# A change to a kernel

A Trainium2 kernel in Tile. Each change is traced through the code before it is run; then its result is given, and at the end why.

## The inputs

From the reference program:

~~~python
kernel_name = 'mk_sandwich_d1_jaxref_r2_48c96b'
~~~

The reference program's inputs, by name, type and shape:

~~~text
L0_attn_r: float32 [8, 2048, 512]
L0_attn_B_re: float32 [64]
L0_attn_B_im: float32 [64]
L0_attn_C_re: float32 [512, 64]
L0_attn_C_im: float32 [512, 64]
L0_attn_P_re: float32 [64]
L0_attn_P_im: float32 [64]
L0_attn_Q_re: float32 [64]
L0_attn_Q_im: float32 [64]
L0_attn_diag_re: float32 [64]
L0_attn_diag_im: float32 [64]
L0_attn_step: float32 [1]
L0_attn_D: float32 [1]
L0_ffn_wf: float32 [512, 512]
L0_ffn_uf: float32 [512, 512]
L0_ffn_bf: float32 [512]
L0_ffn_wi: float32 [512, 512]
L0_ffn_ui: float32 [512, 512]
L0_ffn_bi: float32 [512]
L0_ffn_wc: float32 [512, 512]
L0_ffn_uc: float32 [512, 512]
L0_ffn_bc: float32 [512]
L0_ffn_wo: float32 [512, 512]
L0_ffn_uo: float32 [512, 512]
L0_ffn_bo: float32 [512]
L0_ffn_in_c: float32 [512]
~~~

## The kernel

This version passes the check below. Parts that the changes do not touch are left out, as marked.

~~~python
import math
from contextlib import ExitStack
import numpy as np
import concourse.bass as bass
import concourse.tile as tile
from concourse import mybir
from concourse._compat import with_exitstack
F16 = mybir.dt.float16
F32 = mybir.dt.float32
I32 = mybir.dt.int32
AF = mybir.ActivationFunctionType
ALU = mybir.AluOpType
AX = mybir.AxisListType
PSUM = bass.MemoryType.PSUM
DRAM = bass.MemoryType.DRAM
P = 128
L = 2048
H = 512
NB = 8
NS = 64
NJ = L // P
G = 32
NG = H // G
GB = G * NB
HS = 16
EPS = 1e-5
SC = 32.0
SW = 64.0
# ... lines 29 to 36 stand in the diff
@with_exitstack
def s4_gated_block(ctx, tc, a, dbg=None):
    nc = tc.nc
    V, S, T, Q = nc.vector, nc.scalar, nc.tensor, nc.gpsimd
    dma = nc.sync.dma_start
    const = ctx.enter_context(tc.tile_pool(name="const", bufs=1))
    dram = ctx.enter_context(tc.tile_pool(name="dram", bufs=1, space=DRAM))
# ... lines 44 to 49 stand in the diff
    jmat = cst[:, P : 2 * P]
    ccos = cst[:, 2 * P : 2 * P + NJ]
    csin = cst[:, 2 * P + NJ : 2 * P + 2 * NJ]
    cnco = cst[:, 2 * P + 2 * NJ : 2 * P + 3 * NJ]
    sg = cst[:, 2 * P + 3 * NJ : 2 * P + 3 * NJ + 1]
    nsg = cst[:, 2 * P + 3 * NJ + 1 : 2 * P + 3 * NJ + 2]
    kctx = ExitStack()
    kp = kctx.enter_context(tc.tile_pool(name="kp", bufs=1))
    pcol = kp.tile([P, 10], F32, name="pcol")
    dma(out=pcol, in_=a["pcol"])
    def col(i):
        return pcol[:, i : i + 1]
    at16 = kp.tile([P, 2, P], F16, name="at16")
    bm16 = kp.tile([P, 2, P], F16, name="bm16")
    aps = kp.tile([P, LEV + 1, 2, P], F16, name="aps")
    ch16 = kp.tile([P, 2, H], F16, name="ch16")
    unsc = const.tile([P, 1], F32, name="unsc")
    def split(hi, lo, src):
        S.activation(hi, src, AF.Copy)
        V.tensor_tensor(lo, src, hi, ALU.subtract)
    nhalf = const.tile([P, NB], F32, name="nhalf")
    V.memset(nhalf, -0.5)
    mu1 = kp.tile([P, NJ, NB], F32, name="mu1")
    rs1 = kp.tile([P, NJ, NB], F32, name="rs1")
    cb = kctx.enter_context(tc.tile_pool(name="cb", bufs=2))
    ectx, mctx, rctx, pctx = ExitStack(), ExitStack(), ExitStack(), ExitStack()
    ce = ectx.enter_context(tc.tile_pool(name="ce", bufs=1))
    cm = mctx.enter_context(tc.tile_pool(name="cm", bufs=1))
    cr = rctx.enter_context(tc.tile_pool(name="cr", bufs=2))
    xp = pctx.enter_context(tc.tile_pool(name="xs", bufs=2, side="right"))
    pm_ = kctx.enter_context(tc.tile_pool(name="pm", bufs=2, space=PSUM))
    with ExitStack() as sctx:
        sp = sctx.enter_context(tc.tile_pool(name="setup", bufs=1, side="right"))
        ps = sctx.enter_context(tc.tile_pool(name="setup_ps", bufs=2, space=PSUM))
        lamb = sp.tile([P, 2 * NS], F32, name="lamb")
        dma(out=lamb, in_=a["lamb"])
        prow = sp.tile([2, 3, 2, NS], F32, name="prow")
        dma(out=prow, in_=a["prow"])
        sg2 = sp.tile([2, 2], F32, name="sg2")
        dma(out=sg2, in_=a["sg2"])
        NQ = NJ
        dri = cb.tile([P, 2, NQ, NS], F32, name="dri", tag="m", bufs=4)
        ck = cb.tile([P, 3, H], F32, name="ck", tag="t0", bufs=3)
        craw, cs, kk = ck[:, 0], ck[:, 1], ck[:, 2]
# ... lines 94 to 101 left out
        hs = sp.tile([P, 1], F32, name="hs")
# ... lines 103 to 123 left out
        wc = sp.tile([P, 4], F32, name="wc")
        tw = sp.tile([P, 1], F32, name="tw")
        sb2 = sp.tile([P, 1], F32, name="sb2")
        for i, (x1, x2) in enumerate(((B1, B2), (P1, P2))):
# ... lines 128 to 185 left out
        psw = ps.tile([P, P], F32, name="pt")
        for c in range(2):
            T.matmul(psw[:, 0:4], lhsT=s8[:, c].rearrange("p d n -> p (d n)"), rhs=ident[0:8, 4 * c : 4 * c + 4], start=(c == 0), stop=(c == 1))
        cf = sp.tile([P, 4], F32, name="cf")
# ... lines 190 to 198 left out
        pq = sp.tile([2, 2, 2, NS], F32, name="pq")
# ... lines 200 to 248 left out
        T.matmul(pe, lhsT=av.rearrange("p c n -> p (c n)"), rhs=bv.rearrange("p c n -> p (c n)"), start=True, stop=True)
        pt = ps.tile([P, P], F32, name="pt")
        T.matmul(pt, lhsT=bv.rearrange("p c n -> p (c n)"), rhs=av.rearrange("p c n -> p (c n)"), start=True, stop=True)
# ... lines 252 to 266 left out
        for lv in range(1, LEV + 1):
            pe = ps.tile([P, P], F32, name="pe")
            T.matmul(pe, lhsT=atr, rhs=e, start=True, stop=True)
            pt = ps.tile([P, P], F32, name="pt")
            T.matmul(pt, lhsT=e, rhs=atr, start=True, stop=True)
            e2, etr2, atr2 = et("e"), et("etr"), sq16[:, lv]
            V.tensor_tensor(e2, pe, e, ALU.add)
            V.tensor_tensor(etr2, pt, etr, ALU.add)
            V.tensor_tensor(atr2, etr2, ident, ALU.add)
            e, etr, atr = e2, etr2, atr2
            double_v(lv - 1, atrs[-1])
            atrs.append(atr)
            keep_a(lv, e)
        split(at16[:, 0, :], at16[:, 1, :], atr)
# ... lines 281 to 288 left out
        pm = ps.tile([P, P], F32, name="pt")
        T.transpose(pm[0:1, :], mxx, ident)
# ... lines 291 to 294 left out
        pm2 = ps.tile([P, P], F32, name="pe")
        T.matmul(pm2[:, 0:1], lhsT=orow, rhs=mrow[:, 0:1], start=True, stop=True)
# ... lines 297 to 300 left out
        V.tensor_scalar(svi, mall.bitcast(I32), -1.0, float(253 << 23), ALU.mult, ALU.add)
        sv = svi.bitcast(F32)
        V.tensor_scalar(unsc, mall, 2.0 / SC, None, ALU.mult)
        vs = sq16[:, LEV + 2]
        V.tensor_scalar(vs, vv, sv, None, ALU.mult)
        pb = ps.tile([P, P], F32, name="pt")
        T.transpose(pb, vs, ident)
        split(bm16[:, 0, :], bm16[:, 1, :], pb)
        V.tensor_scalar(cs, craw, nsg, SC, ALU.mult, ALU.mult)
        split(ch16[:, 0, :], ch16[:, 1, :], cs)
        pkk = ps.tile([P, H], F32, name="ptr")
        T.matmul(pkk, lhsT=vs, rhs=cs, start=True, stop=True)
        V.tensor_copy(kk, pkk)
        dsc = sp.tile([P, 1], F32, name="dsc")
        V.tensor_scalar(dsc, col(DD), sv, SC, ALU.mult, ALU.mult)
        V.tensor_scalar(kk[0:1, :], kk[0:1, :], dsc[0:1], None, ALU.add)
# ... lines 317 to 347 stand in the diff
    with ExitStack() as cctx:
        px = cctx.enter_context(tc.tile_pool(name="px", bufs=3, space=PSUM, reuse_waits="tile"))
        py = cctx.enter_context(tc.tile_pool(name="py", bufs=3, space=PSUM, reuse_waits="tile"))
        us, xs_, ms, t0s, xgs, pxs, pys, ys = ({} for _ in range(8))
        def stats(j):
            HB, nd = NB // 2, ND[j]
            mv = xp.tile([P, NB, 2], F32, name="mv")
            sm = xp.tile([P, 3, NB], F32, name="sm")
            ve = xp.tile([P, NB], F32, name="ve")
            st = xp.tile([P, NB, 6], F32, name="st")
            xh = []
            for i in range(2):
                tag = ("y", "xg", "y", "xg", "u2")[(2 * j + i) % 5]
                xh.append((cr if tag == "xg" else ce if tag == "u2" else cb).tile([P, HB, H], F32, name="xs", tag=tag, bufs=1 if tag == "u2" else 2))
                dma(out=xh[i], in_=a["rr"][j, :, i * HB : (i + 1) * HB])
            row = lambda b: xh[b // HB][:, b % HB, :]
            for b in range(nd):
                V.bn_stats(st[:, b, :], row(b))
                V.bn_aggr(mv[:, b, :], st[:, b, :])
            na = NB - nd
            for b in range(na):
                jk = xp.tile([P, H], F16, name="jk", bufs=1)
                S.activation(jk, row(nd + b), AF.Copy, accum_out=sm[:, 0, b : b + 1])
            S.mul(sm[:, 1, 0:na], sm[:, 0, 0:na], -1.0 / H)
            for b in range(na):
                jk = xp.tile([P, H], F16, name="jk", bufs=1)
                S.activation(jk, row(nd + b), AF.Square, bias=sm[:, 1, b : b + 1], accum_out=sm[:, 2, b : b + 1])
            Q.tensor_scalar(ve[:, 0:nd], mv[:, 0:nd, 1], EPS, None, ALU.add)
            Q.tensor_scalar(ve[:, nd:], sm[:, 2, 0:na], 1.0 / H, EPS, ALU.mult, ALU.add)
            Q.tensor_tensor(rs1[:, j, :], ve, nhalf, ALU.pow)
            Q.tensor_copy(mu1[:, j, 0:nd], mv[:, 0:nd, 0])
            Q.tensor_scalar(mu1[:, j, nd:], sm[:, 1, 0:na], -1.0, None, ALU.mult)
            xc = xp.tile([P, 2 * G, NB], F32, name="xc")
            for i in range(2):
                bs = slice(i * HB, (i + 1) * HB)
                Q.tensor_tensor(xc[:, :, bs].rearrange("p h b -> p b h"), xh[i][:, :, 0 : 2 * G], mu1[:, j, bs, None].to_broadcast([P, HB, 2 * G]), ALU.subtract)
            V.tensor_tensor(xc, xc, rs1[:, j, None, :].to_broadcast([P, 2 * G, NB]), ALU.mult)
            for g in range(2):
                xv = xc[:, g * G : (g + 1) * G]
                S.activation(us[g][:, j, 0], xv, AF.Copy)
                Q.tensor_tensor(us[g][:, j, 1], xv, us[g][:, j, 0], ALU.subtract)
        def load_x(g):
            us[g] = (cb, cr, ce)[g % 3].tile([P, NJ, 2, G, NB], F16, name="u", tag=f"u{g % 3}", bufs=1)
            for jq in range(NJ // JQ):
# ... lines 392 to 419 left out
        def chain_lo(g, j):
            x, pxt = xs_[g], pxs.pop((g, j))
            if j:
                T.matmul(pxt, lhsT=at16[:, 0, :], rhs=x[:, j - 1, 1, :], start=False, stop=True)
            split(x[:, j, 0, :], x[:, j, 1, :], pxt)
# ... lines 425 to 427 left out
        def load_taps(g):
            for sl in (2 * g, 2 * g + 1):
                t0 = cb.tile([P, 2, P, HS], F16, name="t0", bufs=3)
                base = kpad[:, sl, 1 : P + 1, :]
                tap = bass.AP(base.tensor, base.offset, [[HS, P], [2 * P * H, 2], [1, P * HS]])
                dma(out=t0.rearrange("p i t h -> p i (t h)"), in_=tap)
                t0s[sl] = t0
                m = cb.tile([P, 2, P, HS], F16, name="m", bufs=4)
                Q.tensor_copy(m[:, :, 0:4, :], mb[:, :, :, sl * HS : (sl + 1) * HS])
                ms[sl] = m
        def tap_step(sl, lv, k):
            m, n = ms[sl], 1 << lv
            kw = min(n, 512 // HS)
            pmt = pm_.tile([P, 512], F32, name="pmt")
            pv = pmt[:, 0 : kw * HS]
            mm3(pv, lambda i: aps[:, lv, i, :], lambda i: m[:, i, k : k + kw, :].rearrange("p k h -> p (k h)"))
            split(m[:, 0, n + k : n + k + kw, :].rearrange("p k h -> p (k h)"),
                  m[:, 1, n + k : n + k + kw, :].rearrange("p k h -> p (k h)"), pv)
        def tap_steps(g):
            steps = [(lv, k) for lv in range(2, LEV) for k in range(0, 1 << lv, min(1 << lv, 512 // HS))]
            return [(sl, lv, k) for lv, k in steps for sl in (2 * g, 2 * g + 1)]
        def conv_mm(g, hg):
            u, x = us[g], xs_[g]
            if hg % 4 == 0:
                pys[g] = py.tile([P, 4, NJ * NB], F32, name="pyt")
            sl, hm = 2 * g + hg // HS, hg % HS
            t0, m = t0s[sl], ms[sl]
            o = pys[g][:, hg % 4, :]
            mm3(o, lambda i: t0[:, i, :, hm], lambda i: u[:, :, i, hg, :], stop=False)
            mm3(o[:, NB:], lambda i: m[:, i, :, hm], lambda i: x[:, :, i, hg * NB : (hg + 1) * NB], start=False)
        def conv_out(g, c4):
            h4 = c4 * 4 % HS
            if h4 == 0:
                ys[g] = cb.tile([P, NJ * NB, HS], F32, name="y")
            y = ys[g]
            S.activation(y[:, :, h4 : h4 + 4], pys[g].rearrange("p h c -> p c h"), AF.Gelu, scale=unsc)
# ... lines 464 to 469 stand in the diff
            for j0, j1, hn in ((0, JF, HS), (JF, NJ, 4)):
                n = j1 - j0
                for sl in (2 * g, 2 * g + 1):
                    t0, m = t0s[sl], ms[sl]
                    if j0 == 0:
                        yt[sl] = cb.tile([P, NJ * NB, HS], F32, name="y")
                    y = yt[sl][:, j0 * NB : j1 * NB]
                    for h0 in range(0, HS, hn):
                        pyt = py.tile([P, hn, n * NB], F32, name="pyt")
                        for hm in range(h0, h0 + hn):
                            hg = sl % 2 * HS + hm
                            o, c = pyt[:, hm - h0], NB if j0 == 0 else 0
                            mm3(o, lambda i: t0[:, i, :, hm], lambda i: u[:, j0:j1, i, hg, :], stop=False)
                            mm3(o[:, c:], lambda i: m[:, i, :, hm],
                                lambda i: x[:, max(j0 - 1, 0) : j1 - 1, i, hg * NB : (hg + 1) * NB], start=False)
                        S.activation(y[:, :, h0 : h0 + hn], pyt.rearrange("p h c -> p c h"), AF.Gelu, scale=unsc)
# ... lines 486 to 493 stand in the diff
            lv, src = ((0, None), (0, 0), (1, 0), (1, 1))[k]
            mm3(pmt, lambda i: aps[:, lv, i, :], lambda i: ch16[:, i, :] if src is None else mb[:, i, src, :])
            split(mb[:, 0, k, :], mb[:, 1, k, :], pmt)
        for g in range(2):
            us[g] = (cb, cr, ce)[g % 3].tile([P, NJ, 2, G, NB], F16, name="u", tag=f"u{g % 3}", bufs=1)
        for j in range(NJ):
            stats(j)
            for g in range(2):
                if j < NJ - 1:
                    chain_in(g, j)
                    chain_step(g, j)
        for g in range(2):
            load_taps(g)
# ... lines 507 to 545 stand in the diff
                    load_x(g + 2)
                if not nxt:
                    conv_last(g)
# ... lines 549 to 557 stand in the diff
                        d = ND1 if g == 1 else 0
                        while norms and s_ >= d and (s_ == NJ - 1 or len(norms) > 4 + 2 * NJ * (NJ - 1 - s_) // (NJ - d)):
                            norm_x(g + 2, *norms.pop(0))
                    conv_mm(g, 2 * s_)
                    if ahead and s_ < NJ - 1:
                        chain_hi(g + 1, s_)
                    conv_mm(g, 2 * s_ + 1)
                    if ahead and s_ < NJ - 1:
                        chain_lo(g + 1, s_)
                    if ahead and 1 <= s_ <= 12:
# ... lines 568 to 751 stand in the diff
        th = np.pi * (np.arange(L).reshape(P, NJ)) / L
        c = np.cos(th)
        c.reshape(-1)[L // 2] = 0.0
        s = np.sin(th)
        eye = np.eye(P)
        jm = np.zeros((P, P))
        jm[:NS, NS:] = -np.eye(NS)
        jm[NS:, :NS] = np.eye(NS)
        sgn = np.concatenate([-np.ones(NS), np.ones(NS)])[:, None]
        _CONSTS["consts"] = np.concatenate([eye, jm, c, s, -c, sgn, -sgn], axis=1).astype(np.float32)
        _CONSTS["sg2"] = np.array([[1.0, 0.0], [-1.0, 0.0]], np.float32)
    return _CONSTS
def _arrays(d):
    g = lambda n: np.asarray(d[n], dtype=np.float32)
    a = dict(_constants())
    dup = lambda v: np.concatenate([v, v])
    pair = lambda u, v: np.concatenate([u, v])
    qr, qi = g("L0_attn_Q_re"), g("L0_attn_Q_im")
    br, bi = g("L0_attn_B_re"), g("L0_attn_B_im")
    pr, pi = g("L0_attn_P_re"), g("L0_attn_P_im")
    lr, li = g("L0_attn_diag_re"), g("L0_attn_diag_im")
    a["pcol"] = np.stack(
        [dup(qr), dup(qi), pair(br, bi), pair(bi, br), pair(pr, pi), pair(pi, pr), dup(lr), dup(li),
         np.broadcast_to(g("L0_attn_step"), (P,)), np.broadcast_to(g("L0_attn_D"), (P,))], axis=1)
    a["lamb"] = np.broadcast_to(pair(lr, li), (P, 2 * NS))
    a["prow"] = np.stack([np.stack([np.stack([pr, pi]), np.stack([qr, qi]), np.stack([lr, li])]),
                          np.stack([np.stack([pi, pr]), np.stack([qi, qr]), np.stack([lr, li])])])
    a["ct"] = np.concatenate([g("L0_attn_C_re").T, g("L0_attn_C_im").T], axis=0)
    r = g("L0_attn_r").reshape(NB, NJ, P, NG, G)
    a["xr"] = r[:, :, ::-1].transpose(1, 2, 3, 4, 0)
    a["rr"] = g("L0_attn_r").reshape(NB, NJ, P, H)[:, :, ::-1].transpose(1, 2, 0, 3)
# ... lines 783 to 788 stand in the diff
def kernel(**inputs):
    import concourse.bacc as bacc
    from concourse.bass_utils import run_bass_kernel_spmd
    nc = bacc.Bacc("TRN2", target_bir_lowering=False, num_devices=1)
    arrays = {f"in_{k}": v for k, v in _arrays(inputs).items()}
    a = {k[3:]: nc.dram_tensor(k, v.shape, mybir.dt.from_np(v.dtype), kind="ExternalInput").ap() for k, v in arrays.items()}
    a["out"] = nc.dram_tensor("out", (NJ, P, NB, H), F32, kind="ExternalOutput").ap()
    with tile.TileContext(nc, **TCKW) as tc:
        s4_gated_block(tc, a)
    r = run_bass_kernel_spmd(nc, [arrays], core_ids=[0])
    return np.ascontiguousarray(r.results[0]["out"].transpose(2, 0, 1, 3)).reshape(NB, L, H)
~~~

## The check

Each version is built for the chip and then run in the instruction-level simulator with its race detector on. The run must end, and the outputs must be finite and agree with the reference within bounds. A version can fail by a data race, a semaphore race, a deadlock, NaN or inf, wrong values, a read of memory that it has not written, or a refusal by the build. The simulator fills memory that was never written with NaN and refuses most reads of bytes that still belong to an earlier tile. Tile gives a tile its slot at its first write; tiles of one tag take their slots in the order in which the code first writes them, while other ready work may be reordered; a deadlock over slots is found when the kernel is built.

## Change 1, to the kernel above

~~~diff
--- before.py
+++ after.py
@@ -29,8 +29,15 @@
 LEV = 7
 TCKW = dict(schedule_with_timeline_sim=True)
 KT = H // P
-WS = (1, 4, 6, 8, 10, 11, 13, 14)
-JF = 2
+JF = 4
+QC = 4
+BP = 2 * P
+NQB = NJ // QC
+FA11, FA12, FN22, FS1, FS2, FS3, FS4 = range(7)
+FB11, FB22, FB21, FT1, FT3, FT2, FT4 = range(7)
+UX, UY, UV, UZ = range(4)
+FIRST = (((FA11, FB11, UX), (FS2, FT2, UY)), ((FS1, FT1, UV), (FS3, FT3, UZ)))
+THEN = ((FA12, FB21, UX), (FN22, FT4, UZ), (FS4, FB22, UV))
 ND1 = 3
 ND = (2, 2, 3, 3, 3, 3) + (5,) * 10
 QRE, QIM, B1, B2, P1, P2, LRE, LIM, STEP, DD = range(10)
@@ -44,6 +51,10 @@
     kpad = dram.tile([2, H // HS, 2 * P, HS], F16, name="kpad")
     y_d = dram.tile([NJ, P, H // HS, NB, HS], F32, name="y_d")
     x1_d = dram.tile([NJ, P, NB, H], F32, name="x1_d")
+    z_d = dram.tile([NJ, P, NB, H], F32, name="z_d")
+    u_d = dram.tile([NJ, P, H], F32, name="u_d")
+    wf_d = dram.tile([7, P, 2, 7, 2, BP], F16, name="wf_d")
+    uo_d = dram.tile([KT, P, 2, H], F16, name="uo_d")
     cst = const.tile([P, 2 * P + 3 * NJ + 2], F32, name="cst")
     dma(out=cst, in_=a["consts"])
     ident = cst[:, 0:P]
@@ -317,31 +328,63 @@
         split(kh[:, 0, :], kh[:, 1, :], kk)
         for hl in range(2):
             dma(out=kpad[hl, :, P : 2 * P].rearrange("g t h -> t g h"), in_=kh[:, hl, :].rearrange("p (g h) -> p g h", h=HS))
-    WORDER = (0, 1, 2, 4, 5, 6, 3, 7)
-    wts, wls, wpool = {}, {}, {}
-    def open_weights(n, bufs):
-        wpool[n] = ctx.enter_context(tc.tile_pool(name=f"fw{n}", bufs=bufs, side="right", reuse_waits="tile"))
-    def weight_load(w, k, n):
-        wls[w, k] = wpool[n].tile([P, 2, H], F32, name="wl")
-        d = dma(out=wls[w, k], in_=a["wt"][w, k : k + 2].rearrange("k p m -> p k m"))
-        if w in WORDER[6:]:
-            tc.keep_in_program_order(d)
-    def weight_split(w, k, n):
-        if w not in wts:
-            i = WORDER.index(w)
-            wts[w] = wpool[0 if i < 2 else 1 if i < 6 else 3].tile([P, 2, KT, H], F16, name=f"w{w}", bufs=1)
-        hi, lo, wl = wts[w][:, 0, k : k + 2], wts[w][:, 1, k : k + 2], wls.pop((w, k))
-        S.activation(hi, wl, AF.Copy, scale=SW)
-        V.scalar_tensor_tensor(lo, wl, SW, hi, ALU.mult, ALU.subtract)
+    WORDER = (0, 1, 2, 4, 5, 6, 3)
+    wjob = {}
+    def weight_pieces(w, i):
+        sc = SW if w in (0, 1, 2, 3) else SW / 2
+        def halves(dst, src, scale):
+            S.activation(dst[0], src, AF.Copy, scale=scale)
+            V.scalar_tensor_tensor(dst[1], src, scale, dst[0], ALU.mult, ALU.subtract)
+        def load():
+            wl = wjob[w, i] = FJ.tile([P, 2, H], F32, name="wl")
+            dma(out=wl, in_=a["wt"][w].rearrange("(a k) p m -> p k a m", a=2)[:, i])
+        def sums(part):
+            wl = wjob[w, i]
+            a11, a21, a12 = wl[:, 0, 0:BP], wl[:, 0, BP:], wl[:, 1, 0:BP]
+            if part == 0:
+                ws = wjob["s", w, i] = FJ.tile([P, 4, BP], F32, name="ws")
+                V.tensor_tensor(ws[:, 0], a21, wl[:, 1, BP:], ALU.add)
+                V.tensor_tensor(ws[:, 2], a11, a21, ALU.subtract)
+            else:
+                ws = wjob["s", w, i]
+                V.tensor_tensor(ws[:, 1], ws[:, 0], a11, ALU.subtract)
+                V.tensor_tensor(ws[:, 3], a12, ws[:, 1], ALU.subtract)
+        def plain():
+            wl = wjob.pop((w, i))
+            wr = FJ.tile([P, 3, 2, BP], F16, name="wr")
+            halves((wr[:, 0:2, 0], wr[:, 0:2, 1]), wl[:, :, 0:BP], sc)
+            halves((wr[:, 2, 0], wr[:, 2, 1]), wl[:, 1, BP:], -sc)
+            dma(out=wf_d[WORDER.index(w), :, i, 0:3], in_=wr)
+        def summed():
+            ws = wjob.pop(("s", w, i))
+            wq = FJ.tile([P, 4, 2, BP], F16, name="wq")
+            halves((wq[:, :, 0], wq[:, :, 1]), ws, sc)
+            dma(out=wf_d[WORDER.index(w), :, i, 3:7], in_=wq)
+        return load, lambda: sums(0), lambda: sums(1), plain, summed
+    def out_pieces(i):
+        def load():
+            wl = wjob[7, i] = FJ.tile([P, 2, H], F32, name="wl")
+            dma(out=wl, in_=a["wt"][7, 2 * i : 2 * i + 2].rearrange("k p m -> p k m"))
+        def split_():
+            wl = wjob.pop((7, i))
+            wq = FJ.tile([P, 2, 2, H], F16, name="wq")
+            S.activation(wq[:, :, 0], wl, AF.Copy, scale=SW / 2)
+            V.scalar_tensor_tensor(wq[:, :, 1], wl, SW / 2, wq[:, :, 0], ALU.mult, ALU.subtract)
+            dma(out=uo_d[2 * i : 2 * i + 2].rearrange("k p a m -> p k a m"), in_=wq)
+        return load, lambda: None, lambda: None, lambda: None, split_
+    def first_piece(gt, m):
+        un = FJ.tile([P, H], F32, name="un")
+        dma(out=un, in_=a["un"][gt, m])
+        V.scalar_tensor_tensor(un, un, 1.0, c0r, ALU.mult, ALU.mult, accum_out=puc[:, gt, m : m + 1])
     def mm3(out, w, x, start=True, stop=True):
         T.matmul(out, lhsT=w(0), rhs=x(0), start=start, stop=False)
         T.matmul(out, lhsT=w(1), rhs=x(0), start=False, stop=False)
         T.matmul(out, lhsT=w(0), rhs=x(1), start=False, stop=stop)
-    yrow = {}
-    def yload(q, cj, tp, sl=slice(0, H // HS)):
-        if (q, cj, tp) not in yrow:
-            yrow[q, cj, tp] = FE.tile([P, H // HS, 2, HS], F32, name=f"y{cj}", bufs=1)
-        dma(out=yrow[q, cj, tp][:, sl], in_=y_d[2 * q + cj, :, sl, 2 * tp : 2 * tp + 2])
+    ytile = {}
+    def yload(Q_, tp, cj, sl=slice(0, H // HS)):
+        if (Q_, tp, cj) not in ytile:
+            ytile[Q_, tp, cj] = FE.tile([P, H // HS, 2, HS], F32, name="y", bufs=2)
+        dma(out=ytile[Q_, tp, cj][:, sl], in_=y_d[QC * Q_ + cj, :, sl, 2 * tp : 2 * tp + 2])
     JQ = 8
     JP = 2
     MAN = {mybir.EngineType.PE, mybir.EngineType.Activation, mybir.EngineType.DVE, mybir.EngineType.Pool}
@@ -464,6 +507,10 @@
             if h4 == HS - 4:
                 sl = (g * G + c4 * 4) // HS
                 dma(out=y_d[:, :, sl].rearrange("j p b h -> p j (b h)"), in_=y.rearrange("p (j b) h -> p j (b h)", b=NB))
+        def weights(w):
+            i = WORDER.index(w)
+            wts[w] = (FW if i < 2 else FV if i == 2 else FT).tile([P, 2, 7, 2, BP], F16, name=f"w{w}", bufs=1)
+            d = dma(out=wts[w], in_=wf_d[i])
         def conv_last(g):
             u, x = us[g], xs_[g]
             yt = {}
@@ -486,8 +533,8 @@
                     d = dma(out=y_d[j0:j1, :, sl].rearrange("j p b h -> p j (b h)"), in_=y.rearrange("p (j b) h -> p j (b h)", b=NB))
                 if j0 == 0:
                     with tc.issue_after(d.ins):
-                        for cj in range(2):
-                            yload(0, cj, 0, slice(2 * g, 2 * g + 2))
+                        for cj in (0, 2):
+                            yload(0, 0, cj, slice(2 * g, 2 * g + 2))
         mb = cm.tile([P, 2, 4, H], F16, name="mb")
         for k in range(4):
             pmt = pm_.tile([P, 512], F32, name="pmt")
@@ -507,39 +554,53 @@
             for st_ in tap_steps(g):
                 tap_step(*st_)
         pctx.close()
-        wa = [(w, k, 0) for w in WORDER[:2] for k in (0, 2)]
-        wb = [(w, k, i % 2) for i, (w, k) in enumerate((w, k) for w in WORDER[2:6] for k in (0, 2))]
-        wjobs = {
-            1: {4 * i: (wa[i - 1 : i] if i else [], wa[i : i + 1]) for i in range(4)},
-            2: {1: (wa[3:], [])},
-            NG - 3: {12: ([], wb[:1])},
-            NG - 2: {0: ([], wb[1:2])},
-        }
-        for i, s_ in enumerate(WS):
-            wjobs[NG - 2][s_] = (wb[i : i + 1], wb[i + 2 : i + 3])
+        jobs = [weight_pieces(w, i) for w in WORDER for i in range(2)] + [out_pieces(i) for i in range(2)]
+        firsts = [(gt, m) for gt in range(3) for m in range(KT)]
+        JS = (2, 5, 8, 12)
+        work = {}
+        def at(g, s_, f):
+            work.setdefault((g, s_), []).append(f)
+        for n, job in enumerate(jobs):
+            if n < NG - 3:
+                at(n + 1, 0 if n == 0 else -1, job[0])
+                for s_, f in zip(JS, job[1:]):
+                    at(n + 1, s_, f)
+                if n + 1 < NG - 3:
+                    at(n + 1, 9, jobs[n + 1][0])
+            else:
+                s0 = 5 * (n - NG + 3)
+                for k, f in enumerate(job):
+                    at(NG - 2, s0 + k, f)
+        for n, (gt, m) in enumerate(firsts):
+            at(n + 1, 14, lambda gt=gt, m=m: first_piece(gt, m))
+        wts = {}
         for g in range(NG):
             nxt, nn = g + 1 < NG, g < NG - 2
             ahead = g > 0 and nxt
             if g == 1:
-                open_weights(0, 1)
+                FJ = ctx.enter_context(tc.tile_pool(name="fj", bufs=1, side="right", reuse_waits="tile"))
+                c0r = FJ.tile([P, H], F32, name="c0r")
+                dma(out=c0r, in_=a["c0r"])
+                puc = FJ.tile([P, 3, KT], F32, name="puc")
             if g == NG - 2:
                 rctx.close()
-                open_weights(1, 1)
+                FW = ctx.enter_context(tc.tile_pool(name="fw", bufs=1, side="right", reuse_waits="tile"))
+                for w in range(2):
+                    weights(w)
             if not nxt:
                 ectx.close()
-                FR = ctx.enter_context(tc.tile_pool(name="fr", bufs=1, side="right", reuse_waits="tile"))
-                fcol = FR.tile([P, 4, KT], F32, name="fcol")
+                FV = ctx.enter_context(tc.tile_pool(name="fv", bufs=1, side="right", reuse_waits="tile"))
+                weights(2)
+                FE = ctx.enter_context(tc.tile_pool(name="fe", bufs=1, side="right", reuse_waits="tile"))
+                fcol = FE.tile([P, 4, KT], F32, name="fcol")
                 dma(out=fcol, in_=a["fcol"])
-                bo = FR.tile([P, H], F32, name="bo")
-                dma(out=bo, in_=a["bo"])
-                for cj in range(2):
-                    yload(0, cj, 0, slice(2 * g - 2, 2 * g))
+                for cj in (0, 2):
+                    yload(0, 0, cj, slice(0, 2 * g))
             with tc.manual_schedule(engines=MAN):
                 if ahead:
                     load_taps(g + 1)
                     if g == NG - 2:
                         mctx.close()
-                        FE = ctx.enter_context(tc.tile_pool(name="fe", bufs=1, side="right", reuse_waits="tile"))
                     taps = tap_steps(g + 1)
                     chain_in(g + 1, 0)
                 if nn:
@@ -549,9 +610,6 @@
                     continue
                 norms = [(k - lag, part) for k in range(NJ // JP + 1) for part, lag in ((0, 0), (2, 1), (1, 0), (3, 1))]
                 for s_ in range(NJ):
-                    if g == NG - 2 and s_ == 11:
-                        for cj in range(2):
-                            yload(0, cj, 0, slice(0, 2 * g))
                     if s_ % 2 == 0 and s_:
                         conv_out(g, s_ // 2 - 1)
                     if nn:
@@ -568,184 +626,278 @@
                         tap_step(*taps[s_ - 1])
                     if ahead and s_ < NJ - 2:
                         chain_in(g + 1, s_ + 1)
-                    if g in wjobs:
-                        for (w, kk_, n) in wjobs[g].get(s_, ((), ()))[0]:
-                            weight_split(w, kk_, n)
-                        for (w, kk_, n) in wjobs[g].get(s_, ((), ()))[1]:
-                            weight_load(w, kk_, n)
+                    for f in work.get((g, s_), ()):
+                        f()
                 conv_out(g, NJ // 2 - 1)
     kctx.close()
-    FT = ctx.enter_context(tc.tile_pool(name="ft", bufs=2, reuse_waits="tile"))
-    FW2 = wpool[3] = ctx.enter_context(tc.tile_pool(name="fw3", bufs=1, reuse_waits="tile"))
-    pz = ctx.enter_context(tc.tile_pool(name="pz", bufs=1, space=PSUM, reuse_waits="tile"))
-    pg = ctx.enter_context(tc.tile_pool(name="pg", bufs=3, space=PSUM, reuse_waits="tile"))
+    FT = ctx.enter_context(tc.tile_pool(name="ft", bufs=1, reuse_waits="tile"))
+    pu = ctx.enter_context(tc.tile_pool(name="pu", bufs=3, space=PSUM, reuse_waits="tile"))
+    pq_ = ctx.enter_context(tc.tile_pool(name="pq", bufs=1, space=PSUM, reuse_waits="tile"))
     def lnstat(src, tag):
         n = len(src)
-        st = FT.tile([P, n, 6], F32, name="st" + tag)
-        mv = FT.tile([P, n, 2], F32, name="mv" + tag, bufs=4)
+        st = FE.tile([P, n, 6], F32, name="st" + tag)
+        mv = FE.tile([P, n, 2], F32, name="mv" + tag, bufs=2)
         for i, v in enumerate(src):
             V.bn_stats(st[:, i], v)
         for i in range(n):
             V.bn_aggr(mv[:, i], st[:, i])
-        rs = FT.tile([P, n], F32, name="rs" + tag, bufs=4)
+        rs = FE.tile([P, n], F32, name="rs" + tag, bufs=2)
         V.tensor_scalar(rs, mv[:, :, 1], EPS, None, ALU.add)
         Q.tensor_tensor(rs, rs, nhalf[:, 0:n], ALU.pow)
         return [(mv[:, i, 0:1], rs[:, i : i + 1]) for i in range(n)]
-    x1s, xts, xns, c16, cst_ = {}, {}, {}, {}, {}
-    NQB = NJ // 2
-    BP = 2 * P
-    def prep(q, t, cjs=(0, 1)):
-        for cj in cjs:
-            if t % 2 == 0 and (q or t):
-                yload(q, cj, t // 2)
-        xv, yv = {}, {}
-        for cj in cjs:
-            r = FR.tile([P, H], F32, name=f"xr{cj}")
-            dma(out=r, in_=a["r"][t, (2 * q + cj) * P : (2 * q + cj + 1) * P])
-            xv[cj] = r.rearrange("p (g h) -> p g h", h=HS)
-            yv[cj] = yrow[q, cj, t // 2][:, :, t % 2]
-        for cj, (mu, rs) in zip(cjs, lnstat(yv.values(), "y")):
-            x1 = x1s[q, t, cj] = FT.tile([P, H], F32, name="x1", bufs=4)
-            x1v = x1.rearrange("p (g h) -> p g h", h=HS)
-            V.tensor_scalar(x1v, yv[cj], mu, rs, ALU.subtract, ALU.mult)
-            V.tensor_tensor(x1v, x1v, xv[cj], ALU.add)
-            dma(out=x1_d[2 * q + cj, :, t], in_=x1)
-    def norm(q, t, cjs=(0, 1)):
-        x1 = [x1s.pop((q, t, cj)) for cj in cjs]
-        for i, (mu, rs) in enumerate(lnstat(x1, "x")):
-            xn = xns[q, t, cjs[i]] = FT.tile([P, H], F32, name="xn", bufs=4)
-            V.tensor_scalar(xn, x1[i], mu, rs, ALU.subtract, ALU.mult)
-    def turn(q, t, cjs=(0, 1)):
-        if (q, t) not in xts:
-            xts[q, t] = FT.tile([P, 2, KT, BP], F16, name="xt", bufs=11)
-        xt = xts[q, t]
-        for cj in cjs:
-            xn = xns.pop((q, t, cj))
-            pt = pz.tile([P, KT, P], F32, name="pt", tag="pz" if (q, cj) == (0, 1) else "pt")
-            for k in range(KT):
-                T.transpose(pt[:, k], xn[:, k * P : (k + 1) * P], ident)
-            cs = slice(cj * P, (cj + 1) * P)
-            split(xt[:, 0, :, cs], xt[:, 1, :, cs], pt)
-    def scan(q, t, mr=range(KT)):
-        xt = xts[q, t]
-        for m in mr:
-            ms = slice(m * P, (m + 1) * P)
-            pfi = pg.tile([P, 2, BP], F32, name="pfi")
-            pgg = pg.tile([P, BP], F32, name="pgg")
-            outs = (pfi[:, 0], pfi[:, 1], pgg)
-            for gt in range(3):
-                for k in range(KT):
-                    mm3(outs[gt], lambda i: wts[gt][:, i, k, ms], lambda i: xt[:, i, k], start=(k == 0 and gt != 1), stop=(t == 0 and k == KT - 1 and gt != 0))
-            if t:
-                for gt in range(3):
-                    for k in range(KT):
-                        mm3(outs[gt], lambda i: wts[4 + gt][:, i, k, ms], lambda i: c16[q, t - 1, k][:, i], start=False, stop=(k == KT - 1 and gt != 0))
-            bs = bias if t else bias0
-            gate = []
-            for gt in range(3):
-                r = FT.tile([P, BP], F32, name=f"gate{gt}")
-                S.activation(r, outs[gt], AF.Tanh, scale=gsc[gt], bias=bs[:, gt, m : m + 1])
-                gate.append(r)
-            cd = cst_[q, t, m] = FT.tile([P, BP], F32, name=f"cd{m}")
-            ch = c16[q, t, m] = FT.tile([P, 2, BP], F16, name=f"ch{m}")
-            a2 = FT.tile([P, BP], F32, name="a2")
-            if t:
-                V.scalar_tensor_tensor(a2, gate[0], 1.0, cst_[q, t - 1, m], ALU.add, ALU.mult)
+    xrs, xas, xfs, cds, units, gates, zts, us_, cfs, heads = {}, {}, {}, {}, {}, {}, {}, {}, {}, {}
+    def scaled(out, x, mu, rs):
+        nm = FE.tile([P, 1], F32, name="nm", bufs=4)
+        Q.scalar_tensor_tensor(nm, mu, -1.0, rs, ALU.mult, ALU.mult)
+        S.activation(out, x, AF.Identity, scale=rs, bias=nm)
+    def prep(q, tp, cj):
+        c, k = QC * q + cj, (q, tp, cj)
+        xas = xrs
+        def load():
+            if k not in ytile:
+                yload(*k)
+            xr = xas[k] = FJ.tile([P, 2, H], F32, name="xr", tag="wl")
+            dma(out=xr, in_=a["r"][2 * tp : 2 * tp + 2, c * P : (c + 1) * P].rearrange("t p h -> p t h"))
+        def stat():
+            y = ytile[k]
+            xas[k, 0] = lnstat([y[:, :, t] for t in range(2)], "y")
+        def sum_():
+            y, xr = ytile.pop(k), xas.pop(k)
+            for t, (mu, rs) in enumerate(xas.pop((k, 0))):
+                yv, xv = y[:, :, t], xr[:, t].rearrange("p (g h) -> p g h", h=HS)
+                scaled(yv, yv, mu, rs)
+                Q.tensor_tensor(xv, yv, xv, ALU.add)
+            dma(out=x1_d[c, :, 2 * tp : 2 * tp + 2], in_=xr)
+        return load, stat, sum_
+    def turn(q, t, i):
+        k = (q, t, i)
+        def load():
+            xas[k] = []
+            for h in range(2):
+                x = FE.tile([P, H], F32, name="xa", bufs=2)
+                dma(out=x, in_=x1_d[QC * q + i + 2 * h, :, t])
+                xas[k].append(x)
+        def stat():
+            xas[k, 0] = lnstat(xas[k], "x")
+        def norm():
+            for x, (mu, rs) in zip(xas[k], xas.pop((k, 0))):
+                scaled(x, x, mu, rs)
+        def split_():
+            if i == 0:
+                xfs[q, t] = (FE, FT)[t % 2].tile([P, 7, 2, 2, BP], F16, name="xf")
+            xf, xa = xfs[q, t], xas.pop(k)
+            pt = pq_.tile([P, 2, KT, P], F32, name="pt")
+            for h in range(2):
+                for k_ in range(KT):
+                    T.transpose(pt[:, h, k_], xa[h][:, k_ * P : (k_ + 1) * P], ident)
+            cs = slice(i * P, (i + 1) * P)
+            b1 = FJ.tile([P, 2, 2, P], F32, name="b1", tag="un")
+            ts = FJ.tile([P, 4, 2, P], F32, name="ts", tag="ws")
+            S.activation(b1, pt[:, :, 0:2], AF.Copy)
+            V.tensor_tensor(ts[:, 0:2], pt[:, 1].rearrange("p (a k) c -> p a k c", a=2), b1, ALU.subtract)
+            V.tensor_tensor(ts[:, 2], pt[:, 1, 2:4], ts[:, 0], ALU.subtract)
+            V.tensor_tensor(ts[:, 3], ts[:, 2], pt[:, 0, 2:4], ALU.subtract)
+            for f, src in ((slice(0, 3, 2), pt[:, 0].rearrange("p (a k) c -> p a k c", a=2)), (1, pt[:, 1, 2:4]), (slice(3, 7), ts)):
+                split(xf[:, f, 0, :, cs], xf[:, f, 1, :, cs], src)
+        return load, stat, norm, split_
+    def mms(u, prods, w, x, opens, stop):
+        seen = set()
+        n = [(f, b, d, k, i) for f, b, d in prods for k in range(2) for i in range(3)]
+        for j, (f, b, d, k, i) in enumerate(n):
+            bank = d // 2
+            T.matmul(u[:, d], lhsT=w(f, b, i == 1, k), rhs=x(f, b, i == 2, k), start=opens and bank not in seen,
+                     stop=stop and j == len(n) - 1, skip_group_check=True)
+            seen.add(bank)
+    def views(key):
+        q, t, kind, n = key
+        xf = xfs[q, t]
+        if kind == "z":
+            cs = slice(n * P, (n + 1) * P)
+            return (lambda f, b, l, k: xf[:, b, int(l), k, cs], lambda f, b, l, k: wts[3][:, k, f, int(l)]), None
+        ms = slice(n * P, (n + 1) * P)
+        w, uw, cf = wts[kind], wts.get(4 + kind), cfs.get((q, t - 1))
+        return ((lambda f, b, l, k: w[:, k, f, int(l), ms], lambda f, b, l, k: xf[:, b, int(l), k]),
+                (lambda f, b, l, k: uw[:, k, f, int(l), ms], lambda f, b, l, k: cf[k][:, b, int(l)]))
+    def places(key, prods):
+        return [(f, b, {UV: UZ, UZ: UV}.get(d, d) if key[2] == "z" else d) for f, b, d in prods]
+    def part_x(key):
+        u = units[key] = pu.tile([P, 4, BP], F32, name="u")
+        for pr in FIRST:
+            mms(u, places(key, pr), *views(key)[0], True, not key[1] or key[2] == "z")
+    def part_c(key):
+        q, t, kind, n = key
+        u, z = units[key], kind == "z"
+        if t and not z:
+            mms(u, FIRST[0][:1] + FIRST[1] + FIRST[0][1:], *views(key)[1], False, True)
+        if z:
+            g = zts[key] = FJ.tile([P, 4, BP], F32, name="zt", tag="ws")
+        else:
+            g = gates[key] = FJ.tile([P, 4, BP], F32, name="gate2", tag="wq") if kind == 2 else FT.tile([P, 4, BP], F32, name=f"gate{kind}")
+        c22, z_, v_ = (g[:, 3], UV, UZ) if z else (g[:, 2], UZ, UV)
+        u2 = u2p[:, len(u2s) % 2]
+        u2s.append(key)
+        S.activation(u2, u[:, UX], AF.Copy)
+        V.tensor_tensor(u2, u2, u[:, UY], ALU.add)
+        V.tensor_tensor(c22, u2, u[:, z_], ALU.add)
+        V.tensor_tensor(c22, c22, u[:, v_], ALU.add)
+        V.tensor_tensor(u[:, 2:4], u[:, 2:4], u2[:, None].to_broadcast([P, 2, BP]), ALU.add)
+        if not z:
+            S.activation(c22, c22, AF.Tanh, scale=gsc[kind], bias=(bias if t else bias0)[:, kind, n + 2 : n + 3])
+    def part_b(key):
+        q, t, kind, n = key
+        u, z = units.pop(key), kind == "z"
+        wx, wc = views(key)
+        mms(u, places(key, THEN), *wx, False, z or not t)
+        if z:
+            zt = zts.pop(key)
+            S.activation(zt[:, 0], u[:, UX], AF.Copy)
+            S.activation(zt[:, 1:3], u[:, 2:4], AF.Copy)
+            for h in range(2):
+                dma(out=z_d[QC * q + n + 2 * h, :, t], in_=zt[:, 2 * h : 2 * h + 2].rearrange("p a b -> p (a b)"))
+            return
+        if t:
+            mms(u, THEN, *wc, False, True)
+        g = gates[key]
+        bs = (bias if t else bias0)[:, kind]
+        act = lambda o, s_, b: S.activation(o, s_, AF.Tanh, scale=gsc[kind], bias=b)
+        act(g[:, 0:2], u[:, 0:3:2], bs[:, n : n + 1])
+        act(g[:, 3], u[:, UZ], bs[:, n + 2 : n + 3])
+        if kind == 2:
+            V.scalar_tensor_tensor(g, gates.pop((q, t, 1, n)), 1.0, g, ALU.add, ALU.mult)
+        elif kind == 0:
+            state(q, t, n)
+    def state(q, t, n):
+        f, ig = gates.pop((q, t, 0, n)), gates.pop((q, t, 2, n))
+        if t == 0:
+            cds[q, n] = FT.tile([P, 4, BP], F32, name=f"cd{n}")
+        cd = cds[q, n]
+        for h in range(2):
+            hs = slice(2 * h, 2 * h + 2)
+            if t == 0:
+                V.tensor_scalar(f[:, hs], f[:, hs], 1.0, c0d[:, n + 2 * h : n + 2 * h + 1], ALU.add, ALU.mult)
             else:
-                V.tensor_scalar(a2, gate[0], 1.0, c0d[:, m : m + 1], ALU.add, ALU.mult)
-            V.scalar_tensor_tensor(gate[1], gate[1], 1.0, gate[2], ALU.add, ALU.mult)
-            V.scalar_tensor_tensor(cd, a2, 0.5, gate[1], ALU.mult, ALU.add)
-            S.activation(ch[:, 0], cd, AF.Copy, scale=0.5)
-            V.scalar_tensor_tensor(ch[:, 1], cd, 0.5, ch[:, 0], ALU.mult, ALU.subtract)
-    uo = {}
-    def zbank(q):
-        if q < NQB - 1:
-            return pz.tile([P, H], F32, name="pz")
-        return pg.tile([P, 2, BP], F32, name="pfi").rearrange("p a b -> p (a b)")
+                V.scalar_tensor_tensor(f[:, hs], f[:, hs], 1.0, cd[:, hs], ALU.add, ALU.mult)
+            V.scalar_tensor_tensor(cd[:, hs], f[:, hs], 0.5, ig[:, hs], ALU.mult, ALU.add)
+        ts = f
+        V.tensor_tensor(ts[:, 0:2], cd[:, 1:3], cd[:, 0:2], ALU.subtract)
+        V.tensor_tensor(ts[:, 2], cd[:, 2], ts[:, 0], ALU.subtract)
+        V.tensor_tensor(ts[:, 3], ts[:, 2], cd[:, 3], ALU.subtract)
+        cf = FT.tile([P, 7, 2, BP], F16, name=f"cf{n}", bufs=2 - n)
+        cfs.setdefault((q, t), []).append(cf)
+        parts = ((0, cd[:, 0]), (slice(3, 5), ts[:, 0:2]), (slice(5, 7), ts[:, 2:4]), (slice(1, 3), cd[:, 2:4]))
+        for fs, src in parts:
+            S.activation(cf[:, fs, 0], src, AF.Copy)
+        for fs, src in parts:
+            V.tensor_tensor(cf[:, fs, 1], src, cf[:, fs, 0], ALU.subtract)
     def last(q):
-        for cj in range(2):
-            cs = slice(cj * P, (cj + 1) * P)
-            z = zbank(q)
-            for k in range(KT):
-                mm3(z, lambda i: c16[q, NB - 1, k][:, i, cs], lambda i: wts[7][:, i, k], start=(k == 0), stop=(k == KT - 1))
-            u_ = FT.tile([P, H], F32, name=f"uo{cj}", bufs=1)
-            V.tensor_tensor(u_, z, bo, ALU.add)
-            uo[q, cj] = u_
-    def head(q, t):
-        hv = []
-        for cj in range(2):
-            cs = slice(cj * P, (cj + 1) * P)
-            z = zbank(q)
-            for k in range(KT):
-                mm3(z, lambda i: xts[q, t][:, i, k, cs], lambda i: wts[3][:, i, k], start=(k == 0), stop=(k == KT - 1))
-            h = FT.tile([P, H], F32, name="h", bufs=4)
-            V.tensor_tensor(h, z, uo[q, cj], ALU.add)
-            S.activation(h, h, AF.Tanh, scale=1.0 / SW)
-            hv.append(h)
-        apart = (q, t) == (NQB - 1, NB - 1)
-        for cj, (mu, rs) in enumerate(lnstat(hv[:1], "h1") + lnstat(hv[1:], "h1") if apart else lnstat(hv, "h")):
-            x1r = FT.tile([P, H], F32, name="x1r", **(dict(tag="x1", bufs=4) if q == NQB - 1 and cj else dict(bufs=3)))
-            dma(out=x1r, in_=x1_d[2 * q + cj, :, t])
-            V.tensor_scalar(hv[cj], hv[cj], mu, rs, ALU.subtract, ALU.mult)
-            (V if (q, t) >= (NQB - 1, NB - 2) else Q).tensor_tensor(x1r, x1r, hv[cj], ALU.add)
-            dma(out=a["out"][2 * q + cj, :, t], in_=x1r)
-    V.tensor_scalar(bo, bo, SW, None, ALU.mult)
+        bo = FJ.tile([P, H], F32, name="bo", tag="un")
+        dma(out=bo, in_=a["bo"])
+        cf = cfs[q, NB - 1]
+        uu = [pu.tile([P, 4, BP], F32, name="u").rearrange("p (a b) c -> p a (b c)", a=2) for _ in range(2)]
+        for k in range(KT):
+            uw = FJ.tile([P, 2, H], F16, name="uw", tag="wr")
+            dma(out=uw, in_=uo_d[k])
+            for cj in range(QC):
+                i, cs = cj // 2, slice(cj % 2 * P, (cj % 2 + 1) * P)
+                bs = ((FB11,) if i == 0 else (FB11, FT1)) if k < 2 else ((FB21,) if i == 0 else (FB22,))
+                for n, b in enumerate(bs):
+                    mm3(uu[i][:, cj % 2], lambda l: cf[k % 2][:, b, l, cs], lambda l: uw[:, l],
+                        start=(k == 0 and n == 0), stop=(k == KT - 1))
+        for cj in range(QC):
+            u_ = FT.tile([P, H], F32, name="zr", bufs=3)
+            V.scalar_tensor_tensor(u_, bo, SW, uu[cj // 2][:, cj % 2], ALU.mult, ALU.add)
+            dma(out=u_d[QC * q + cj], in_=u_)
+    def head(q, cj, t0, tail=False):
+        c, k = QC * q + cj, (q, cj, t0)
+        def load():
+            if c not in us_:
+                us_[c] = FJ.tile([P, H], F32, name="ur", tag="wr")
+                dma(out=us_[c], in_=u_d[c])
+            z = heads[k] = FT.tile([P, H], F32, name="zr", bufs=3)
+            dma(out=z, in_=z_d[c, :, t0])
+        def sum_():
+            z = heads[k]
+            (V if tail else Q).tensor_tensor(z, z, us_[c], ALU.add)
+        def gate():
+            S.activation(heads[k], heads[k], AF.Tanh, scale=1.0 / SW)
+        def stat():
+            x1r = FT.tile([P, H], F32, name="x1r", bufs=2)
+            dma(out=x1r, in_=x1_d[c, :, t0])
+            heads[k, 0] = lnstat([heads[k]], "h") + [x1r]
+        def out():
+            z, ((mu, rs), x1r) = heads.pop(k), heads.pop((k, 0))
+            scaled(z, z, mu, rs)
+            Q.tensor_tensor(x1r, x1r, z, ALU.add)
+            dma(out=a["out"][c, :, t0], in_=x1r)
+        return load, sum_, gate, stat, out
     gsc = (0.5 / SW, 0.5 / SW, 1.0 / SW)
-    bias = FR.tile([P, 3, KT], F32, name="bias")
+    bias = FE.tile([P, 3, KT], F32, name="bias")
+    bias0 = FE.tile([P, 3, KT], F32, name="bias0")
+    c0d = FE.tile([P, KT], F32, name="c0d")
     V.tensor_scalar(bias[:, 0:2], fcol[:, 0:2], 0.5, None, ALU.mult)
     V.tensor_copy(bias[:, 2], fcol[:, 2])
-    c0h = FR.tile([P, 2, KT], F16, name="c0h")
-    V.tensor_copy(c0h[:, 0], fcol[:, 3])
-    V.tensor_tensor(c0h[:, 1], fcol[:, 3], c0h[:, 0], ALU.subtract)
-    c0d = FR.tile([P, KT], F32, name="c0d")
     V.tensor_scalar(c0d, fcol[:, 3], 2.0, None, ALU.mult)
-    bias0 = FR.tile([P, 3, KT], F32, name="bias0")
+    for gt in range(3):
+        V.scalar_tensor_tensor(bias0[:, gt], puc[:, gt], 1.0 if gt == 2 else 0.5, bias[:, gt], ALU.mult, ALU.add)
+    u2p, u2s = FJ.tile([P, 2, BP], F32, name="u2p", tag="c0r"), []
+    def go(*fs):
+        for f in fs:
+            f()
+    pairs = [(q, tp) for q in range(NQB) for tp in range(NB // 2)]
     with tc.manual_schedule(engines=MAN):
-        pc0 = pz.tile([P, H], F32, name="pz")
-        for gt in range(3):
-            for m in range(KT):
-                o = pc0[:, gt * KT + m : gt * KT + m + 1]
-                for k in range(KT):
-                    mm3(o, lambda i: wts[4 + gt][:, i, k, m * P : (m + 1) * P], lambda i: c0h[:, i, k : k + 1],
-                        start=(k == 0), stop=(k == KT - 1))
-        prep(0, 0)
-        norm(0, 0)
-        for gt in range(3):
-            V.scalar_tensor_tensor(bias0[:, gt], pc0[:, gt * KT : (gt + 1) * KT], gsc[gt], bias[:, gt], ALU.mult, ALU.add)
-        turn(0, 0)
-        prep(0, 1)
-        norm(0, 1)
-        scan(0, 0, (0, 1, 2))
-        turn(0, 1)
-        scan(0, 0, (3,))
-        prep(0, 2)
-        norm(0, 2)
-        scan(0, 1, (0, 1, 2))
-        turn(0, 2)
-        scan(0, 1, (3,))
-        prep(0, 3)
-        norm(0, 3)
-        turn(0, 3)
-    AHEAD = 2
+        for i in range(2):
+            for cj in (i, i + 2):
+                go(*prep(0, 0, cj))
+            go(*turn(0, 0, i))
+    for w in WORDER[3:]:
+        weights(w)
     steps = [(q, t) for q in range(NQB) for t in range(NB)]
-    for i, (q, t) in enumerate(steps):
-        if 1 < i < len(steps) - AHEAD:
-            prep(*steps[i + AHEAD])
-            norm(*steps[i + AHEAD])
-            turn(*steps[i + AHEAD])
-        if i > 1:
-            scan(q, t)
-        if i == 2:
-            for w in WORDER[6:]:
-                for k in (0, 2):
-                    weight_load(w, k, k // 2)
-                    weight_split(w, k, k // 2)
-        if q:
-            head(q - 1, t)
-        if t == NB - 1:
-            last(q)
-    for t in range(NB):
-        head(NQB - 1, t)
+    before = None
+    with tc.manual_schedule(engines=MAN):
+        for n, (q, t) in enumerate(steps):
+            side = {}
+            def put(fs, ps):
+                for f, p in zip(fs, ps):
+                    side.setdefault(p, []).append(f)
+            if n + 1 < len(steps):
+                ahead = [((n + 1) // 2 + 1, cj) for cj in ((0, 2) if n % 2 else (1, 3))]
+                if n == 0:
+                    ahead = [(1, cj) for cj in range(QC)]
+                for i, (gp, cj) in enumerate(ahead):
+                    if gp < len(pairs):
+                        d = (3, 7, 9, 13)[i] if n == 0 else (3, 9)[i]
+                        put(prep(*pairs[gp], cj), (d - 2, d, d + 1))
+                for i in range(2):
+                    put(turn(*steps[n + 1], i), ((0, 4, 5, 7), (8, 9, 10, 13))[i])
+            if q:
+                for i in range(4):
+                    r = 4 * t + i
+                    p = ((7, 10, 11, 12, 13), (7, 10, 11, 12, 13), (12, 13, 14, 14, 15), (12, 13, 14, 14, 15)) if t == 0 else (
+                        (0, 2, 3, 5, 6), (0, 2, 3, 5, 6), (6, 8, 9, 12, 13), (6, 8, 9, 12, 13))
+                    put(head(q - 1, r // NB, r % NB), p[i])
+                if t == 0:
+                    put([lambda: last(q - 1)], [6])
+            keys = [(q, t, "z", 0), (q, t, "z", 1)] + [(q, t, gt, mp) for mp in range(2) for gt in (1, 2, 0)]
+            for sl, key in enumerate(keys):
+                part_x(key)
+                if sl == 3:
+                    part_b(before)
+                    before = keys[2]
+                part_c(key)
+                go(*side.get(2 * sl, ()))
+                if before and sl != 2:
+                    part_b(before)
+                if sl != 2:
+                    before = key
+                go(*side.get(2 * sl + 1, ()))
+        part_b(before)
+        last(NQB - 1)
+        rows = [head(NQB - 1, cj, t, True) for cj in range(QC) for t in range(NB)]
+        D = (0, 1, 1, 1, 2)
+        for n in range(len(rows) + max(D)):
+            for st_, d in enumerate(D):
+                if 0 <= n - d < len(rows):
+                    rows[n - d][st_]()
 _CONSTS = {}
 def _constants():
     if not _CONSTS:
@@ -783,6 +935,8 @@
     w = np.stack([g("L0_ffn_" + n) for n in ("wf", "wi", "wc", "wo", "uf", "ui", "uc", "uo")])
     a["wt"] = w.transpose(0, 2, 1).reshape(8, KT, P, H)
     a["fcol"] = np.stack([g("L0_ffn_" + n).reshape(KT, P) for n in ("bf", "bi", "bc", "in_c")]).transpose(2, 0, 1)
+    a["un"] = np.stack([g("L0_ffn_" + n) for n in ("uf", "ui", "uc")]).reshape(3, KT, P, H)
+    a["c0r"] = np.broadcast_to(g("L0_ffn_in_c"), (P, H))
     a["bo"] = np.broadcast_to(g("L0_ffn_bo"), (P, H))
     a["r"] = g("L0_attn_r")
     return {k: np.ascontiguousarray(v) for k, v in a.items()}
~~~

### Trace

1. Diff hunks, in order.
 - Constants: `JF` goes to 4; `QC = 4`, `BP = 256`, `NQB = 4`, and seven-product index tables come in.
 - DRAM: `z_d`, `u_d`, `wf_d`, `uo_d`.
 - Weight jobs: pool `FJ` (one buffer per tag: `wl`, `ws`, `wr`, `wq`, `un`, `c0r`, `puc`), plus `first_piece` and a new `yload`.
 - `weights(w)` loads split weights from `wf_d`.
 - `conv_last` preloads `cj` 0 and 2.
 - The group loop takes a `work` table and pools `FJ`, `FW`, `FV`, `FE`.
 - Tail: pool `pu` (3 buffers, PSUM), `pq_` (1 buffer), the `part_x`/`part_c`/`part_b` units, `last`, `head`, and a new step loop under `manual_schedule`.
 - Host arrays: `un`, `c0r`.

2. Weight jobs. With NG = 16 there are 7·2 + 2 = 16 jobs. Job 0 loads at (1,0); its pieces run at steps 2, 5, 8, 12 of g = 1, and job 1 loads at (1,9). The `-1` entries never run, but is each load made elsewhere? For jobs 1..12 the line `at(n + 1, 9, jobs[n + 1][0])` makes it one group earlier, the last at (12,9) for job 12. Jobs 13, 14, 15 load at steps 0, 5, 10 of g = 14. `plain()` at step 8 is the last reader of `wl`, and the next load is at 9, so the single `wl` slot turns over in code order. Closed.

3. Who writes `wf_d` before it is read? `weights(0)` and `weights(1)` run at g = 14 and read jobs 0..3, finished by g = 4. `weights(2)` at g = 15 reads jobs 4 and 5, and the rest come after the loop. `wr` fills products 0..2 and `wq` fills 3..6, so all seven are covered. Tile tracks the DRAM tiles. `puc` has 12 columns, written by `first_piece` at groups 1..12, step 14, and read later in `bias0`. Closed.

4. PSUM space in the tail. `u` is [P,4,256] fp32, 4 KiB, two banks; three buffers make six. `pt` is [P,2,4,128] fp32, 4 KiB, two banks. The sum is eight, which is what the Trainium skill's PSUM page gives per partition. It fits exactly, so a fourth `u` has nowhere to go.

5. Start flags. `mms` sets `start` once per bank through `seen`. In `FIRST`, the first part writes UX and UY (bank 0) and the second writes UV and UZ (bank 1). The first matmul of each bank clears its bits; the other half then finds them clear and overwrites. The z swap of UV and UZ stays in bank 1. `THEN` opens nothing and adds. The vector add to `u[:, 2:4]` between them leaves the bits set, so later matmuls add to it, as the PSUM page allows. Closed.

6. `zt` shares tag `ws` with one buffer. At sl = 0, `part_c(z0)` writes its `zt`; at sl = 1, `part_c(z1)` writes a new one before `part_b(z0)` fills and stores the old. Does this stop for good? The first write of the new `zt` is `V.tensor_tensor(c22, u2, ...)` on DVE. `part_b(z0)` uses PE matmuls, ACT copies and DMA. Its DVE predecessors, the `u[:, 2:4]` add of `part_c(z0)` among them, are already earlier in the DVE stream. So DVE stalls while PE, ACT and DMA finish z0; with order kept per engine this is a delay, not a cycle. Closed on that reading of `manual_schedule`, whose definition is not printed.

7. Gate slots. Gate 1 of mp = 0 is last read in `part_b(keys[3])` at sl = 4; the next gate 1 is written at sl = 5. Gate 2 is popped in `state` at sl = 5, and the next comes at sl = 6. Closed.

8. Live `u` tiles in the step loop, with three slots.
 - sl 0: `part_x(z0)`; the old `before` is finished. Live: z0.
 - sl 1: `part_x(z1)`, then `part_b(z0)`. Live: z1.
 - sl 2: `part_x(keys[2])`; `if before and sl != 2` skips the finish. Live: z1, keys[2].
 - sl 3: `part_x(keys[3])`. Live: three. `if sl == 3: part_b(before)` finishes z1 and sets `before = keys[2]`. Live: keys[2], keys[3]. Then `part_c(keys[3])`, then `go(*side.get(2 * sl, ()))`, which is position 6, and only after it `part_b(keys[2])`.
 Without side work the peak is exactly three.

9. What runs at position 6? For q ≥ 1 and t = 0: `put([lambda: last(q - 1)], [6])`. `last` takes `uu = [pu.tile([P, 4, BP], F32, name="u")... for _ in range(2)]`, same pool, same tag. Can both be placed? `uu[0]`, first written at k = 0, cj = 0, takes the slot z1 freed. `uu[1]`, first written at k = 0, cj = 2 (i = 1), needs a fourth place. The two other holders are keys[2] and keys[3]; `uu[0]` itself lives on to k = 3.

10. Can keys[2] be freed first, as in step 6? Its remaining accesses are in `part_b(keys[2])`: the `THEN` matmuls on PE, then the tanh reads. Those matmuls come after `last` in the code, on PE, and PE is in `MAN`, so `manual_schedule` holds it to code order. The blocked first write of `uu[1]` is itself a PE matmul. Unlike step 6, waiter and releaser share one engine: the matmul into `uu[1]` waits for matmuls queued behind it. keys[3] is freed later still. This is a cycle, first met at q = 1, t = 0.

11. Could position 6 actually fall after `part_b(keys[2])`? `2 * sl` with sl = 3 is 6 and is fetched before the `if before and sl != 2` line; the fetch after it is position 7. No. The closing `last(NQB - 1)` follows `part_b(before)` with nothing live and fits.

12. Other places, briefly. Head loads at t = 0 begin at position 7, after `last`'s `u_d` store at 6. Within a block of the step loop `ur` changes c at t = 2, 4, 6, after the older rows' sums. Exact SBUF totals cannot be formed from the printed lines.

13. Weighing: the `u` slot cycle needs no particular timing, only PE order, and the build's scheduler has to place those slots. A looser order on PE is the one way out. The forecast is a deadlock over `pu` slots, reported while the kernel is built.

Verdict before the run: it deadlocks (chance of passing: 9 in 100).

### Result

The version was refused by the build.

~~~text
ValueError: I-9207: Engine Pool is invalid for TensorScalarPtr instruction. Must be DVE. A scalar_tensor_tensor runs only on the Vector engine (DVE), and the compiler refuses the program. Use nc.vector.scalar_tensor_tensor
  line 850, in s4_gated_block: go(*prep(0, 0, cj))
  line 845, in go: f()
  line 668, in sum_: scaled(yv, yv, mu, rs)
  line 651, in scaled: Q.scalar_tensor_tensor(nm, mu, -1.0, rs, ALU.mult, ALU.mult)
~~~

## Trying a fix

The message refuses a `scalar_tensor_tensor` placed on Pool. At line 845 `go` runs `sum_` of `prep(0, 0, cj)`, called at 850; `sum_` calls `scaled` at 668, and line 651 issues `Q.scalar_tensor_tensor(nm, mu, -1.0, rs, ALU.mult, ALU.mult)`, where `Q` is `nc.gpsimd`. The change brought in that line; no other printed line issues this operation on `Q`. A repair can form -mu times rs on an engine that has the instruction; `V` keeps it one instruction, for all callers of `scaled`.

Behind it stands the cycle of steps 9 and 10: at position 6 `last` needs two `u` tiles while `keys[2]` and `keys[3]` hold two of three slots. At position 3 `part_b(z0)` has run, only z1 is live, and both `cf` tiles are already written.

~~~diff
--- before.py
+++ after.py
@@ -649,5 +649,5 @@
     def scaled(out, x, mu, rs):
         nm = FE.tile([P, 1], F32, name="nm", bufs=4)
-        Q.scalar_tensor_tensor(nm, mu, -1.0, rs, ALU.mult, ALU.mult)
+        V.scalar_tensor_tensor(nm, mu, -1.0, rs, ALU.mult, ALU.mult)
         S.activation(out, x, AF.Identity, scale=rs, bias=nm)
     def prep(q, tp, cj):
@@ -877,5 +877,5 @@
                     put(head(q - 1, r // NB, r % NB), p[i])
                 if t == 0:
-                    put([lambda: last(q - 1)], [6])
+                    put([lambda: last(q - 1)], [3])
             keys = [(q, t, "z", 0), (q, t, "z", 1)] + [(q, t, gt, mp) for mp in range(2) for gt in (1, 2, 0)]
             for sl, key in enumerate(keys):
~~~

The Vector engine accepts the moved operation, and its inputs come from earlier code, so its wait on Pool's `rs` closes no cycle. At position 3, z1 plus the two tiles of `last` make three `u` slots; `u_d` is still stored before the head loads at position 7. The previous heads have freed `zr` and `wr`. Printed tail pools total about 206 KiB, close to the limit. The main risk is another fault hidden in the long new tail, never yet built. Chance of passing: 66 in 100.

The patched version passed the check.

The patched version passes, so the refusal is gone and no later fault shows in the check; it was not run on a chip. Moving the instruction to `V` cures the fault and gives up only its place on Pool. No run moved the instruction and kept `last` at position 6, so the slot cycle rests on the count in the code. Position 7 would also leave two `u` slots free, if `last` were put before the head loads.

## Why change 1 failed

The deciding rule is the build's own: a `scalar_tensor_tensor` runs only on the Vector engine. Before the change, the printed lines gave Pool only `tensor_scalar`, `tensor_tensor` and `tensor_copy`.

The second rule, not shown by a run, is that, where an engine is held to code order, a first write waiting for a slot must not stand ahead, on that engine, of the work that frees the slot. Before the change `last` took one `zbank` at a time and had no unfinished unit around it.

On a chip. The build refuses this version, so no program exists and nothing reaches a chip.

The trace in hindsight. No step visited `scaled`. Step 1 lists the tail's pools and units but leaves out this helper, and no later step asked whether each new operation is allowed on its engine. The printed code held a clue: every other `scalar_tensor_tensor` is issued as `V.`.

Steps 8 to 11 named a different fault, the `pu` slot cycle. The refusal came first, so that fault was never run by itself. On the printed lines the count holds, and the patched version does not have the cycle. Step 13 therefore ranked first a fault that lies later in the code than the refused line.

To carry over. When a change puts arithmetic on the Pool engine, compare each operation with those the passing code already issues there; one that is new there is not thereby wrong, but whether the engine has it must be checked. A `scalar_tensor_tensor` on `nc.gpsimd` is refused by the build, before any slot or ordering question in later code is reached.
